# A change to a kernel

A Trainium2 kernel in raw Bass. Each change is traced through the code before it is run; then its result is given, and at the end why.

## The inputs

From the reference program:

~~~python
kernel_name = 'mk_decoder_postln_d2_seqx_r8_702ef8'
~~~

The reference program's inputs, by name, type and shape:

~~~text
x: float32 [16, 100, 128]
ctx_1024: float32 [16, 1444, 128]
_lenS2: int32 [16]
L0_attn_decay: float32 [128]
L0_attn_Wr: float32 [128, 128]
L0_attn_br: float32 [128]
L0_attn_Wg: float32 [128, 128]
L0_attn_bg: float32 [128]
L0_attn_Wo: float32 [128, 128]
L0_attn_bo: float32 [128]
L0_attn_ln_w: float32 [128]
L0_attn_ln_b: float32 [128]
L0_xattn_Wq: float32 [128, 1024]
L0_xattn_Wk: float32 [128, 1024]
L0_xattn_Wv: float32 [128, 1024]
L0_xattn_Wo: float32 [1024, 128]
L0_xattn_q_norm_w: float32 [64]
L0_xattn_k_norm_w: float32 [64]
L0_ffn_router_weight: float32 [8, 128]
L0_ffn_router_bias: float32 [8]
L0_ffn_gate_up_proj: float32 [8, 128, 512]
L0_ffn_gate_up_bias: float32 [8, 512]
L0_ffn_down_proj: float32 [8, 256, 128]
L0_ffn_down_bias: float32 [8, 128]
L1_attn_Wq: float32 [128, 128]
L1_attn_bq: float32 [128]
L1_attn_Wk: float32 [128, 128]
L1_attn_bk: float32 [128]
L1_attn_Wv: float32 [128, 128]
L1_attn_bv: float32 [128]
L1_attn_Wo: float32 [128, 128]
L1_attn_bo: float32 [128]
L1_xattn_Wq: float32 [16, 128, 8]
L1_xattn_bq: float32 [16, 8]
L1_xattn_Wk: float32 [16, 128, 8]
L1_xattn_bk: float32 [16, 8]
L1_xattn_Wv: float32 [16, 128, 8]
L1_xattn_bv: float32 [16, 8]
L1_xattn_Wo: float32 [128, 128]
L1_xattn_bo: float32 [128]
L1_ffn_gate_w: float32 [128, 8]
L1_ffn_gate_b: float32 [8]
L1_ffn_W1: float32 [8, 128, 512]
L1_ffn_b1: float32 [8, 512]
L1_ffn_W2: float32 [8, 512, 128]
L1_ffn_b2: float32 [8, 128]
~~~

## The kernel

This version passes the check below. Parts that the changes do not touch are left out, as marked.

~~~python
from contextlib import ExitStack
import concourse.bass as bass
from concourse import mybir
ALU = mybir.AluOpType
ACT = mybir.ActivationFunctionType
F32 = mybir.dt.float32
BF16 = mybir.dt.bfloat16
F32R = mybir.dt.float32r
I32 = mybir.dt.int32
AX_X = mybir.AxisListType.X
B, L, D = 16, 100, 128
T = B * L
S = 1444
CH = 12
# ... lines 15 to 22 left out
STACK = 3 * 4 * HD1
# ... lines 24 to 29 left out
def off(c):
    return SP_FULL * c + min(c, S % CH)
class Net:
# ... lines 33 to 42 left out
    def ps(self, name, n=1):
        return self.ctx.enter_context(self.nc.psum_tensor(name, [128, n, 512], F32))
# ... lines 45 to 49 left out
def norm_tokens(nc, tag, k, x, xT=None, gain=None, shift=None, out=None):
    with Net(nc) as n:
# ... lines 52 to 55 left out
        turned = n.ps(f"{tag}_turned", 4)
# ... lines 57 to 120 left out
def recurrence(nc, k, x_steps, hidden, pairs, parts):
    with Net(nc) as n:
# ... lines 123 to 128 left out
        zp = n.ps("zp", 4)
        pred = n.ps("pred", 2)
# ... lines 131 to 214 left out
def opening(nc, k, hidden, y, x, xT, wkT, wvT, wo, wkq, wvo, parts, kss):
    GROUPS, N = 4, 4 * L
    with Net(nc) as n:
# ... lines 218 to 232 left out
        hid = n.ps("open_hid", 2)
        turned = n.ps("open_turned", 2)
        prod = n.ps("open_prod", 2)
        wprod = n.ps("open_wvo", 2)
# ... lines 237 to 257 left out
        def _(pe):
# ... lines 259 to 264 left out
            def turn(v, g):
# ... lines 266 to 292 left out
            def key_norm(s):
# ... lines 294 to 299 left out
                at, heads = slice(off(c), off(c) + rows(c)), slice(512 * (s % 2), 512 * (s % 2) + 512)
# ... lines 301 to 308 left out
            turn(0, 0)
            key_norm(0)
            project(0)
            turn(0, 1)
            key_norm(1)
            project(1)
            turn(0, 2)
            key_norm(2)
            project(2)
            turn(0, 3)
# ... lines 319 to 321 left out
            for g in range(GROUPS):
                turn(1, g)
# ... lines 324 to 451 left out
def project_add(nc, k, tag, inT, weight, bias_row, x):
    with Net(nc) as n:
        prod = n.ps(f"{tag}_prod", 4)
# ... lines 455 to 474 left out
def cross_attention_0(nc, k, ctxT_d, ctxN_d, x, xT, wq, wkq, wvo, ctx_in, ctx_high, ctx_low, wk_high, wk_low, kss, ahead):
    NS = 2 * CH
    with Net(nc) as n:
# ... lines 478 to 498 left out
        ring = n.ps("ring", 4)
        pvb = n.ps("pvb", 2)
        knb = n.ps("knb", 1)
        qb = n.ps("qb", 1)
# ... lines 503 to 525 left out
        s_exp = n.sem("s_exp")
# ... lines 527 to 541 left out
        def unit(b, i):
            if isinstance(b, int) and b == B - 1 and i >= OUT:
                return UNITS * B + i - OUT
            if isinstance(b, int) and b == B:
                return UNITS * B + 2 + i
            return UNITS * (b + 1) + i - QUERIES
        def twice(b, i):
            return 5 if isinstance(b, int) and b == -1 and i == OUT - 1 else 1
# ... lines 550 to 552 left out
        def with_done(j, s):
            return 1 + DONE if isinstance(j, int) and j == 0 and s == DONE else 1
        before = [("q", QUERIES), ("q", QUERIES + 1)] + [("k", s) for s in range(DONE, DONE + 8)]
# ... lines 556 to 560 left out
        def norm_bank(j, s):
            return pvb if isinstance(j, int) and j == 0 and s % 2 else knb
# ... lines 563 to 593 left out
        def _(pe):
            def key_norm_unit(j, u, s):
                c = s // 2
                if not (isinstance(j, int) and j == 0):
# ... lines 598 to 600 left out
                at, heads = slice(off(c), off(c) + rows(c)), slice(512 * (s % 2), 512 * (s % 2) + 512)
# ... lines 602 to 605 left out
            def qbank(b, i):
                if not (isinstance(b, int) and b == -1 and i == QUERIES):
# ... lines 608 to 628 left out
            def out_unit(b, i, half, done):
                qbank(b, i)
                pe.wait_ge(s_oraw, done)
                for a in range(4):
                    h = 4 * (i % 2) + a
                    t = pe.matmul(qb[0:L, 0, a * D:(a + 1) * D], oraw[:, h * L:(h + 1) * L], wvo[:, 8 * half + h, :],
                                  start=True, stop=True)
                t.then_inc(s_qunit, 1)
            def slot(b, i):
                if not (isinstance(b, int) and b == 0 and i < 2):
                    pe.wait_ge(s_free, ITEMS * b + i - 1)
                return 2 * (i % 2)
            def den_item(b, i, half, done):
                r = slot(b, i)
                pe.wait_ge(s_acc, done)
                for h in range(8):
                    t = pe.matmul(ring[0:L, r, h:h + 1], acc[half][:, h * L:(h + 1) * L],
                                  k["ones"][0:SP_MAX, 0:1], start=True, stop=True)
                t.then_inc(s_item, 1)
            def score(b, u, s):
                half, c = s // CH, s % CH
                if c == 0:
                    pe.wait_ge(s_qfree, unit(b - 1, ABSORBS + (4 if half else 2)))
                r = slot(b, item_of[s])
                for a in range(2):
                    at = slice(off(c), off(c) + rows(c))
                    heads = slice(half * HALF + a * 4 * L, half * HALF + (a + 1) * 4 * L)
                    dst = ring[0:rows(c), r + a, 0:4 * L]
# ... lines 657 to 659 left out
                t.then_inc(s_item, 2 if isinstance(b, int) and b == 0 and s == TAIL_STEP - 1 else 1)
            def weigh(b, u, s):
                c = s % CH
                if c == 0 and not (isinstance(b, int) and b == 0 and s == 0):
                    pe.wait_ge(s_oraw, 2 * b + s // CH)
                pe.wait_ge(s_exp, NS * b + s + 1)
                for a in range(2):
                    t = pe.matmul(pvb[:, a, 0:4 * L], ctxN[u][0:rows(c), c, :],
# ... lines 668 to 711 left out
        def _(act):
            def keep_high(j, u):
                act.wait_ge(s_ctx_in, 16 * j)
                if not (isinstance(j, int) and j < 2):
                    act.wait_ge(s_free, ITEMS * (j - 1))
                act.activation(ctx_high[u][:, :], ctx_in[:, :], ACT.Copy).then_inc(s_ctx_high, 1)
# ... lines 718 to 721 left out
            def square(j, s):
                r = rows(s // 2)
                act.wait_ge(s_kn, NS * j + s + 1)
                if not (isinstance(j, int) and j == 0 and s < DONE + 2):
# ... lines 726 to 735 left out
            def batch(b, u, nth, prep=True, tail=True):
                for s in range(NS):
# ... lines 738 to 744 left out
                    act.activation(p[s % 4][0:r, :], p[s % 4][0:r, :], ACT.Exp,
                                   bias=bias[u][0:r, c:c + 1]).then_inc(s_exp, 1)
                    for i in norms_at[s][1:] if prep else []:
                        square(b + 1, i)
                    if prep and s == 0:
                        keep_high(b + 1, 1 - u)
# ... lines 751 to 766 left out
        def _(pool):
# ... lines 768 to 771 left out
            def take_tokens(j):
                if not (isinstance(j, int) and j == 0):
# ... lines 774 to 778 left out
            def batch(b, u, nth, prep=True, tail=True):
                for s in range(NS):
                    half, c = s // CH, s % CH
# ... lines 782 to 790 left out
                    if c == 1:
                        if not (isinstance(b, int) and b == 0):
                            pool.wait_ge(s_item, ITEMS * b + TAIL_ITEM + 1 if half else ITEMS * (b - 1) + DEN_ITEM + 1)
                        pool.wait_ge(s_exp, NS * b + s + 1)
                        pool.tensor_tensor(acc[half][0:r, :], p[(s - 1) % 4][0:r, :], p[s % 4][0:r, :],
                                           ALU.add).then_inc(s_acc, 2)
                    else:
                        pool.wait_ge(s_exp, NS * b + s + 1)
                        pool.wait_ge(s_acc, NS * b + s)
                        pool.tensor_tensor(acc[half][0:r, :], acc[half][0:r, :], p[s % 4][0:r, :],
# ... lines 801 to 805 left out
        def _(dve):
# ... lines 807 to 831 left out
            def take_absorbed(b, u, i):
                heads = slice(4 * L * (i - ABSORBS), 4 * L * (i - ABSORBS + 1))
# ... lines 834 to 836 left out
            def add_out(b, i, to, half, den):
# ... lines 838 to 841 left out
                for a in range(4):
# ... lines 843 to 845 left out
                    t = dve.scalar_tensor_tensor(out=xb, in0=qb[0:L, 0, a * D:(a + 1) * D],
                                                 scalar=rden[:, half, h:h + 1], in1=xb,
# ... lines 848 to 852 left out
            def scale_scores(b, u, s):
                half, c = s // CH, s % CH
# ... lines 855 to 858 left out
                if not (isinstance(b, int) and b == 0 and s < 4):
                    dve.wait_ge(s_pv, NS * b + s - 3)
                    dve.wait_ge(s_acc, NS * b + s - 3)
                scale = krs[u][0:r, c, 8 * half:8 * half + 8].rearrange("p (a h) -> p a h", a=2)
                dve.tensor_tensor(p[s % 4][0:r, :].rearrange("p (a h l) -> p a h l", a=2, h=4),
                                  ring[0:r, 2 * (i % 2):2 * (i % 2) + 2, 0:4 * L].rearrange("p a (h l) -> p a h l", h=4),
                                  scale.unsqueeze(3).to_broadcast([r, 2, 4, L]), ALU.mult)\
                   .then_inc(s_free, 2 if isinstance(b, int) and b == 0 and s == TAIL_STEP - 1 else 1)
            def take_bias(j, u):
                if not (isinstance(j, int) and j < 2):
                    dve.wait_ge(s_exp, NS * (j - 1))
                dve.tensor_scalar(bias[u][:, :], k["mask_bias"][:, bass.ds(j, 1), :].rearrange("p b c -> p (b c)"),
                                  0.0, None, ALU.add).then_inc(s_bias, 1)
            def take_sums(b, half):
                dve.wait_ge(s_pv, NS * b + CH * (half + 1))
                dve.tensor_copy(oraw[:, :].rearrange("p (a n) -> p a n", a=2), pvb[:, :, 0:4 * L]).then_inc(s_oraw, 1)
            def take_softmax_sums(b, i, half):
                dve.wait_ge(s_item, ITEMS * b + i + 1)
                dve.reciprocal(rden[:, half, :], ring[0:L, 2 * (i % 2), 0:8]).then_inc(s_free, 1)
# ... lines 878 to 930 left out
def mixture(nc, tag, k, x, xT, w_up, b_up, w_down, b_downT, router, r_row, gated, out=None):
# ... lines 932 to 936 left out
    with Net(nc) as n:
# ... lines 938 to 950 left out
        wide = n.ps(f"{tag}_wide", 1)
        turned = n.ps(f"{tag}_turned", 1)
        down = n.ps(f"{tag}_down", 2)
        banks = n.ps(f"{tag}_banks", 4)
# ... lines 955 to 984 left out
        s_turn = k["mix_sems"]["turn"]
        s_add = k["mix_sems"]["add"]
        U = chunks * E
        SLOTS = 4 // products
# ... lines 989 to 1004 left out
        def tokens_of(g):
            return slice(g * N, (g + 1) * N)
        def lagged(g, e):
            return (g, e) if e >= 0 else (g - 1, E + e)
        def first(g, e=0, m=1):
            return isinstance(g, int) and g == 0 and e < m
        @block.tensor
        def _(pe):
# ... lines 1013 to 1036 left out
            def spread(g, e):
                if not first(g, e):
# ... lines 1039 to 1041 left out
            def ups(g, e):
                if isinstance(g, int) and e % 2 == 0:
                    pe.wait_ge(s_wl, e // 2 + 1)
                for j in range(chunks):
                    u = chunks * e + j
                    if not first(g, u, SLOTS):
                        if gated:
                            pe.wait_ge(s_gate, U * g + u + 1 - SLOTS)
                            pe.wait_ge(s_up, U * g + u + 1 - SLOTS)
                        else:
                            pe.wait_ge(s_hid, U * g + u + 1 - SLOTS)
                    for v in range(products):
                        dst = banks[:, products * (u % SLOTS) + v, 0:N]
                        at = slice((v * chunks + j) * D, (v * chunks + j + 1) * D)
# ... lines 1056 to 1060 left out
            def downs(g, e):
                pe.wait_ge(s_hid, E * g + e + 1 if gated else U * g + chunks * (e + 1))
                if not first(g, e, 2):
# ... lines 1064 to 1068 left out
            def turn(g):
                pe.wait_ge(s_total, (E - 1) * (g + 1))
                if not first(g):
# ... lines 1072 to 1108 left out
            def group(g):
                for e in range(E):
                    spread(g, e)
                    ups(g, e)
                    if e == LAG:
                        turn(g - 1)
# ... lines 1115 to 1118 left out
            turn(3)
        def take_shares(act, g, e):
            act.wait_ge(s_wide, E * g + e + 1)
            if not first(g, e, BUFS):
                act.wait_ge(s_part, E * g + e + 1 - BUFS)
            act.activation(share[e % BUFS][:, :], wide[:, 0, 0:N], ACT.Copy).then_inc(s_share, 1)
        def weigh(dve, g, e):
            dve.wait_ge(s_down, E * g + e + 1)
            dve.wait_ge(s_share, E * g + e + 1)
            if e == 0 and not first(g):
                dve.wait_ge(s_turn, g)
            if e == 1 and not first(g):
# ... lines 1131 to 1140 left out
        def add_up(pool, g, e):
            pool.wait_ge(s_part, E * g + e + 1)
            if not first(g, e, 2):
# ... lines 1144 to 1258 left out
        if gated:
# ... lines 1260 to 1262 left out
            def _(act):
                def take_ups(g, e):
                    if not first(g, e, 2):
# ... lines 1266 to 1320 left out
            def _(dve):
                def clip_gate(g, e, j):
                    dve.wait_ge(s_mm, U * g + 2 * e + j + 1)
                    if j == 0 and not first(g, e, 2):
# ... lines 1325 to 1331 left out
                def join(g, e):
                    dve.wait_ge(s_glu, E * g + e + 1)
                    dve.wait_ge(s_clip, E * g + e + 1)
                    if not first(g, e, BUFS):
# ... lines 1336 to 1338 left out
                def clip(g, e):
                    clip_gate(g, e, 0)
                    if not first(g, e):
# ... lines 1342 to 1368 left out
        else:
            @block.scalar
            def _(act):
                def hide(g, e):
                    for j in range(chunks):
                        act.wait_ge(s_mm, U * g + chunks * e + j + 1)
                        if not first(g, e, 2):
# ... lines 1376 to 1452 left out
def linear_attention(nc, k, x, xT):
    W = D + 1
    WO = D + HEADS
    with Net(nc) as n:
# ... lines 1457 to 1465 left out
        banks = n.ps("la_banks", 8)
# ... lines 1467 to 1494 left out
            pe.wait_ge(s_qe, 8)
            for b in range(B):
                t = pe.matmul(banks[:, b // 3, (b % 3) * W:(b % 3 + 1) * W], kf[:, b, :], v1[:, b, :],
                              start=True, stop=True)
                if b % 3 == 2 or b == B - 1:
                    t.then_inc(s_kvm, 1)
            for b in range(B):
                if b % 3 == 0:
                    pe.wait_ge(s_kve, min(b + 3, B))
                t = pe.matmul(banks[0:L, b // 3, (b % 3) * WO:(b % 3 + 1) * WO], qT[:, b * L:(b + 1) * L],
                              kv[:, b, :], start=True, stop=True)
                if b % 3 == 2 or b == B - 1:
                    t.then_inc(s_o, 1)
            for b in range(B):
                if b % 4 == 0:
                    pe.wait_ge(s_oe, 6)
                t = pe.transpose(banks[:, b // 4, (b % 4) * L:(b % 4 + 1) * L], o[:, b, :], k["ident"][0:L, 0:L])
                if b % 4 == 3:
                    t.then_inc(s_turn, 1)
        @block.scalar
        def _(act):
            for g in range(4):
                act.wait_ge(s_qe, 2 * g + 2)
                act.activation(qlow[:, 4 * g * L:4 * (g + 1) * L], qlow[:, 4 * g * L:4 * (g + 1) * L],
                               ACT.Exp).then_inc(s_qx, 1)
            act.wait_ge(s_f, 1)
            act.activation(klow[:, :, :], klow[:, :, :], ACT.Exp).then_inc(s_kx, 1)
            for g in range(4):
                act.wait_ge(s_turn, g + 1)
                act.activation(xT[:, 4 * g * L:4 * (g + 1) * L], banks[:, g, 0:4 * L], ACT.Copy).then_inc(s_te, 1)
        @block.vector
        def _(dve):
            dve.memset(v1[:, :, D:W], 1.0).then_inc(s_one, 1)
            for g in range(4):
                cols = slice(4 * g * L, 4 * (g + 1) * L)
                dve.wait_ge(s_q, g + 1)
                dve.tensor_scalar(qT[:, cols], banks[:, g, 0:4 * L], k["bq1"][:, 0:1], 0.0, ALU.add,
                                  ALU.max).then_inc(s_qe, 1)
                dve.tensor_scalar(qlow[:, cols], banks[:, g, 0:4 * L], k["bq1"][:, 0:1], 0.0, ALU.add,
                                  ALU.min).then_inc(s_qe, 1)
            for r in range(B // 2):
                dve.wait_ge(s_kvp, r + 1)
                bank = banks[0:L, 4 + r % 4, :].rearrange("l (b m) -> l b m", b=2)
                dve.tensor_tensor(kf[:, 2 * r:2 * r + 2, :], bank[:, :, 0:D],
                                  k["bk1_row"][:, :].unsqueeze(1).to_broadcast([L, 2, D]), ALU.add).then_inc(s_ke, 1)
                dve.tensor_tensor(v1[:, 2 * r:2 * r + 2, 0:D], bank[:, :, D:2 * D],
                                  k["bv1_row"][:, :].unsqueeze(1).to_broadcast([L, 2, D]), ALU.add).then_inc(s_ke, 1)
            dve.wait_ge(s_ke, B)
            dve.tensor_scalar(klow[:, :, :], kf[:, :, :], 0.0, None, ALU.min).then_inc(s_f, 1)
            for g in range(4):
                cols = slice(4 * g * L, 4 * (g + 1) * L)
                dve.wait_ge(s_qx, g + 1)
                dve.tensor_tensor(qT[:, cols], qT[:, cols], qlow[:, cols], ALU.add).then_inc(s_one, 1)
            dve.wait_ge(s_kx, 1)
            dve.scalar_tensor_tensor(out=kf[:, :, :].rearrange("l b d -> l (b d)"),
                                     in0=kf[:, :, :].rearrange("l b d -> l (b d)"), scalar=0.0,
                                     in1=klow[:, :, :].rearrange("l b d -> l (b d)"),
                                     op0=ALU.max, op1=ALU.add).then_inc(s_f, 1)
            for b in range(B):
                dve.wait_ge(s_kvm, b // 3 + 1)
                m = banks[:, b // 3, (b % 3) * W:(b % 3 + 1) * W]
                dve.tensor_tensor(kv[:, b, 0:D], m[:, 0:D], k["same_head"][:, :], ALU.mult)
                dve.tensor_scalar(kv[:, b, D:WO], k["head_of"][:, :], m[:, D:W], None, ALU.mult).then_inc(s_kve, 1)
            for r in range(6):
                nb = min(3, B - 3 * r)
                dve.wait_ge(s_o, r + 1)
                src = banks[0:L, r, 0:nb * WO].rearrange("l (b m) -> l b m", b=nb)
                rows_ = slice(3 * r, 3 * r + nb)
                dve.tensor_scalar(nrm[:, rows_, :], src[:, :, D:WO], 1e-6, None, ALU.add).then_inc(s_one, 1)
                dve.wait_ge(s_one, 6 + 2 * r)
                dve.reciprocal(rnrm[:, rows_, :], nrm[:, rows_, :]).then_inc(s_one, 1)
                dve.wait_ge(s_one, 7 + 2 * r)
                for b in range(nb):
                    t = dve.tensor_tensor(o[:, 3 * r + b, :].rearrange("l (h d) -> l h d", h=HEADS),
                                          src[:, b, 0:D].rearrange("l (h d) -> l h d", h=HEADS),
                                          over_heads(rnrm[:, 3 * r + b, :], HD1), ALU.mult)
                t.then_inc(s_oe, 1)
# ... lines 1572 to 1577 stand in the diff
    THIRDS = [(off(0), off(4)), (off(4), off(8)), (off(8), S)]
    with Net(nc) as n:
        ctxT = [n.sb(f"c1_ctxT{u}", [D, S]) for u in range(2)]
        khigh = n.sb("c1_khigh", [D, S], F32R)
        klow = n.sb("c1_klow", [D, S], F32R)
        kstack = [n.sb(f"c1_kstack{u}", [D, 4, S], F32R) for u in range(2)]
        k16 = n.sb("c1_k16", [D, S], BF16)
        v = [n.sb(f"c1_v{u}", [SP_MAX, CH, HEADS, VW]) for u in range(2)]
        qT = n.sb("c1_qT", [D, L])
        qbias = n.sb("c1_qbias", [STACK, 4])
        qall = n.sb("c1_qall", [STACK, 4, L])
        qparts = n.sb("c1_qparts", [STACK, 4, L], F32R)
        qstack = [n.sb(f"c1_qstack{u}", [STACK + 1, TILES * D], F32R) for u in range(2)]
        q16 = n.sb("c1_q16", [D, HEADS * L], BF16)
        mx = n.sb("c1_mx", [D, TILES, 3])
        negmx = n.sb("c1_negmx", [D, TILES])
        neg = n.sb("c1_neg", [TILES, D], F32R)
        p = [n.sb(f"c1_p{j}", [SP_MAX, HALF]) for j in range(4)]
        pvs = n.sb("c1_pvs", [D, 2, 2 * L])
# ... lines 1597 to 1604 stand in the diff
        s_ufree = n.sem("c1_s_ufree")
        s_ahead = n.sem("c1_s_ahead")
        s_high = n.sem("c1_s_high")
        s_k16 = n.sem("c1_s_k16")
        s_stack = n.sem("c1_s_stack")
        s_qhigh = n.sem("c1_s_qhigh")
        s_qlow = n.sem("c1_s_qlow")
        s_qstack = n.sem("c1_s_qstack")
        s_q16 = n.sem("c1_s_q16")
        s_neg = n.sem("c1_s_neg")
        s_row = n.sem("c1_s_row")
        s_score = n.sem("c1_s_score")
        s_exp = n.sem("c1_s_exp")
        s_pv = n.sem("c1_s_pv")
        s_take = n.sem("c1_s_take")
        s_fin = n.sem("c1_s_fin")
        s_one = n.sem("c1_s_one")
        s_ones = n.sem("c1_s_ones")
# ... lines 1623 to 1630 stand in the diff
        names = [name for s in range(NS) for name in plan.get(s, [])]
        place = {name: i for i, name in enumerate(names)}
        plan = {s: [place[name] for name in plan[s]] for s in plan}
        UNITS = len(names)
        QALL, QT, TURN = place["queries four"], place["queries"], place["turn maxima"]
        KEYS = {place[f"keys {j}"]: j for j in range(3)}
        VALUES = {place[f"values {j}"]: j for j in range(3)}
        MAXIMA = {place[f"maximum {j}"]: j for j in range(3 * TILES)}
        LAST_KEYS, LAST_MAXIMUM = place["keys 2"], place[f"maximum {3 * TILES - 1}"]
        TURN_SUMS, TURN_CAT, OUT = place["sums"], place["turn cat"], place["out"]
        TAIL = [TURN_SUMS, TURN_CAT, OUT]
        def unit(b, i):
            if isinstance(b, int) and b >= B - 1:
                return UNITS * B + len(TAIL) * (b - (B - 1)) + TAIL.index(i)
            return UNITS * (b + 1) + i
        def counts(b, i):
            if not (isinstance(b, int) and b <= 0):
                return 1
            return 2 if i + 1 in TAIL else 1
        first_plan = [i for i in range(UNITS) if i not in TAIL]
        block = n.ctx.enter_context(nc.Block())
        def batches(eng, batch):
            batch(0, 0, 1, tail=False)
            with eng.Fori(0, (B - 2) // 2) as i:
                batch(2 * i + 1, 1, i + 2)
                batch(2 * i + 2, 0, i + 2)
            batch(B - 1, 1, 0, prep=False)
        def planned(s, prep, tail):
            for i in plan.get(s, []):
                if tail if i in TAIL else prep:
                    yield i
        @block.sync
        def _(sp):
            for sem in k["mix_sems"].values():
                sp.sem_clear(sem)
            def load(b, u):
                sp.dma_start(ctxT[u][:, :], ctxT_d[bass.ds(b, 1), :, :].rearrange("b d s -> (b d) s"))\
                  .then_inc(s_ctx[u], 16)
            def stack_keys(b, u):
                sp.wait_ge(s_ufree, unit(b - 1, LAST_KEYS) + 1)
                for g in range(4):
                    for part, src in enumerate((khigh, khigh, klow)):
                        sp.dma_start(kstack[u][32 * part:32 * part + 32, g, :].bitcast(F32),
                                     src[32 * g:32 * g + 32, :].bitcast(F32)).then_inc(s_stack, 16)
            def send_row(b, u):
                sp.wait_ge(s_ufree, unit(b - 1, TURN) + 1)
                sp.dma_start(qstack[u][STACK:STACK + 1, :].bitcast(F32).rearrange("a (t p) -> a t p", t=TILES),
                             neg[:, :].bitcast(F32)).then_inc(s_row, 16)
            load(0, 0)
            load(1, 1)
            stack_keys(0, 0)
            for dst, src in ahead:
                sp.dma_start(dst, src).then_inc(s_ahead, 16)
            send_row(0, 0)
            with sp.Fori(0, (B - 2) // 2) as i:
                for u in range(2):
                    b = 2 * i + u
                    sp.wait_ge(s_unit, unit(b - 1, LAST_KEYS) + 1)
                    load(b + 2, u)
                    stack_keys(b + 1, 1 - u)
                    send_row(b + 1, 1 - u)
            stack_keys(B - 1, 1)
            send_row(B - 1, 1)
            sp.wait_ge(s_ahead, 16 * len(ahead))
        @block.tensor
        def _(pe):
            def do(b, u, i):
                before = unit(b, i)
                last = isinstance(b, int) and b >= B - 1
                if last:
                    pe.wait_ge(s_ufree, before)
                elif not (isinstance(b, int) and b == -1 and i < SLOTS):
                    pe.wait_ge(s_ufree, before + 1 - SLOTS)
                bank = i % SLOTS
                if i in KEYS:
                    lo, hi = THIRDS[KEYS[i]]
                    t = pe.matmul(aux[:, bank, 0:hi - lo], k["wk2"][:, :], ctxT[u][:, lo:hi], start=True, stop=True)
                elif i == QALL:
                    tokens = xT[:, bass.ds((b + 1) * L, L)]
                    for g in range(4):
                        t = pe.matmul(aux[0:STACK, bank, g * L:(g + 1) * L], k["wq2_thrice"][:, g, :], tokens,
                                      start=True, stop=True)
                elif i == QT:
                    t = pe.matmul(aux[:, bank, 0:L], k["wq2"][:, :], xT[:, bass.ds((b + 1) * L, L)],
                                  start=True, stop=True)
                elif i in VALUES:
                    for a in range(4):
                        c = 4 * VALUES[i] + a
                        t = pe.matmul(aux[0:rows(c), bank, a * D:(a + 1) * D], ctxT[u][:, off(c):off(c) + rows(c)],
                                      k["wv2"][:, :], start=True, stop=True)
                elif i == TURN_SUMS:
                    pe.wait_ge(s_take, 2 * b)
                    for j in range(4):
                        t = pe.transpose(aux[0:L, bank, j * D:(j + 1) * D],
                                         pvs[:, j // 2, (j % 2) * L:(j % 2 + 1) * L], k["ident"][:, :])
                elif i == TURN_CAT:
                    pe.wait_ge(s_ufree, unit(b, TURN_SUMS) + 1)
                    t = pe.transpose(aux[:, bank, 0:L], cat[:, :], k["ident"][0:L, 0:L])
                elif i == OUT:
                    pe.wait_ge(s_ufree, unit(b, TURN_CAT) + 1)
                    t = pe.matmul(aux[0:L, bank, 0:D], catT[:, :], k["wo2T"][:, :], start=True, stop=True)
                elif i in MAXIMA:
                    part, t_ = MAXIMA[i] // TILES, MAXIMA[i] % TILES
                    lo, hi = THIRDS[part]
                    if t_ == 0:
                        pe.wait_ge(s_k16, 3 * (b + 1) + part + 1)
                    if MAXIMA[i] == 0:
                        pe.wait_ge(s_q16, b + 2)
                    m = min(D, HEADS * L - t_ * D)
                    t = pe.matmul(aux[0:m, bank, 0:hi - lo], q16[:, t_ * D:t_ * D + m], k16[:, lo:hi],
                                  start=True, stop=True)
                else:
                    pe.wait_ge(s_neg, b + 2)
                    t = pe.transpose(aux[0:TILES, bank, 0:D], negmx[:, :], k["ident"][:, :])
                t.then_inc(s_unit, counts(b, i))
            def score(b, u, s):
                half, c = s // CH, s % CH
                r = rows(c)
                if s == 0:
# ... lines 1750 to 1771 stand in the diff
            def batch(b, u, nth, prep=True, tail=True):
                if prep:
# ... lines 1774 to 1780 stand in the diff
                    for i in units[first:first + 1]:
                        do(b, 1 - u, i)
                    for back in range(LAG + 1, LAG - 1, -1) if s % 2 else ():
                        if s >= back:
                            weigh(b, u, s - back)
                        elif tail:
                            weigh(b - 1, 1 - u, NS + s - back)
                    for i in units[first + 1:]:
                        do(b, 1 - u, i)
            pe.wait_ge(s_ctx[0], 16)
            for i in first_plan:
                do(-1, 0, i)
            pe.wait_ge(s_ones, 4)
            batches(pe, batch)
            for s in range(NS - LAG, NS):
                weigh(B - 1, 1, s)
            for i in TAIL:
                do(B, 0, i)
        @block.scalar
        def _(act):
            def keep_high(b, third):
                if third == 0 and not (isinstance(b, int) and b == -1):
                    act.wait_ge(s_stack, 12 * 16 * (b + 1))
                    act.wait_ge(s_k16, 3 * (b + 1))
                lo, hi = THIRDS[third]
                i = place[f"keys {third}"]
                act.wait_ge(s_unit, unit(b, i) + 1)
                act.activation(khigh[:, lo:hi], aux[:, i % SLOTS, 0:hi - lo], ACT.Identity,
                               bias=k["bk2"][:, 0:1]).then_inc(s_high, 1)
            def keep_high_queries(b):
                act.wait_ge(s_ufree, unit(b, QALL) + 1)
                if not (isinstance(b, int) and b == -1):
                    act.wait_ge(s_qstack, b + 1)
                act.activation(qparts[:, :, :], qall[:, :, :], ACT.Copy).then_inc(s_qhigh, 1)
            def narrow(b, third):
                if not (isinstance(b, int) and b == -1):
                    act.wait_ge(s_ufree, unit(b, 0))
                act.wait_ge(s_high, 3 * (b + 1) + third + 1)
                lo, hi = THIRDS[third]
                act.activation(k16[:, lo:hi], khigh[:, lo:hi].bitcast(F32), ACT.Copy).then_inc(s_k16, 1)
# ... lines 1821 to 1839 stand in the diff
                keep_high(-1, third)
                narrow(-1, third)
            batches(act, batch)
        @block.gpsimd
        def _(pool):
            def stack_queries(b, u):
                pool.wait_ge(s_ufree, unit(b, QT) + 1)
                if not (isinstance(b, int) and b == -1):
                    pool.wait_ge(s_neg, b + 1)
                pool.tensor_tensor(q16[:, :].rearrange("p (h l) -> p h l", h=HEADS), over_heads(k["head_of"][:, :], L),
                                   qT[:, :].unsqueeze(1).to_broadcast([D, HEADS, L]), ALU.mult).then_inc(s_q16, 1)
                pool.wait_ge(s_qhigh, b + 2)
                pool.wait_ge(s_q16, b + 2)
                low = slice(32, 64)
                pool.tensor_tensor(qparts[low, :, :], qall[low, :, :], qparts[low, :, :].bitcast(F32),
                                   ALU.subtract).then_inc(s_qlow, 1)
                pool.wait_ge(s_qlow, b + 2)
                for g in range(4):
                    t = pool.tensor_tensor(
                        qstack[u][0:STACK, 4 * g * L:4 * (g + 1) * L].rearrange("p (h l) -> p h l", h=4),
                        over_heads(k["head_in_four"][0:STACK, :], L),
                        qparts[:, g, :].bitcast(F32).unsqueeze(1).to_broadcast([STACK, 4, L]), ALU.mult)
                t.then_inc(s_qstack, 1)
            def batch(b, u, nth, prep=True, tail=True):
                if prep:
                    stack_queries(b, 1 - u)
            def set_ones(u):
                pool.memset(kstack[u][STACK:STACK + 1, :, :].bitcast(F32), 1.0).then_inc(s_ones, 1)
            def pad_values(u):
                pool.wait_ge(s_ones, u + 2)
                pool.memset(v[u][:, :, :, HD1:VW], 0.0).then_inc(s_pad, 1)
                pool.wait_ge(s_pad, u + 1)
                pool.memset(v[u][:, :, :, HD1:HD1 + 1], 1.0).then_inc(s_ones, 1)
            set_ones(0)
            pool.wait_ge(s_ones, 1)
            stack_queries(-1, 0)
            pool.wait_ge(s_qstack, 1)
            set_ones(1)
            pad_values(0)
            pad_values(1)
            batches(pool, batch)
        @block.vector
        def _(dve):
            def take(b, u, i):
                dve.wait_ge(s_unit, unit(b, i) + 1)
                bank = aux[:, i % SLOTS, :]
                j = b + 1
                if i in KEYS:
                    lo, hi = THIRDS[KEYS[i]]
                    dve.wait_ge(s_high, 3 * j + KEYS[i] + 1)
                    dve.scalar_tensor_tensor(out=klow[:, lo:hi], in0=bank[:, 0:hi - lo], scalar=k["bk2"][:, 0:1],
                                             in1=khigh[:, lo:hi].bitcast(F32), op0=ALU.add,
                                             op1=ALU.subtract).then_inc(s_ufree, counts(b, i))
                elif i == QALL:
                    if not (isinstance(b, int) and b == -1):
                        dve.wait_ge(s_qlow, j)
                    dve.scalar_tensor_tensor(out=qall[:, :, :], in0=bank[0:STACK, 0:4 * L].rearrange("p (g l) -> p g l", g=4),
                                             scalar=HD1 ** -0.5, in1=over_heads(qbias[:, :], L), op0=ALU.mult,
                                             op1=ALU.add).then_inc(s_ufree, 1)
                elif i == QT:
                    if not (isinstance(b, int) and b == -1):
                        dve.wait_ge(s_q16, j)
                    dve.tensor_scalar(qT[:, :], bank[:, 0:L], k["bq2"][:, 0:1], HD1 ** -0.5, ALU.add,
                                      ALU.mult).then_inc(s_ufree, 1)
                elif i in VALUES:
                    c = 4 * VALUES[i]
                    r = rows(c)
                    dve.tensor_tensor(v[u][0:r, c:c + 4, :, 0:HD1],
                                      bank[0:r, :].rearrange("p (c h d) -> p c h d", c=4, h=HEADS),
                                      bv_rows[0:r, :].rearrange("p (h d) -> p h d", h=HEADS).unsqueeze(1)
                                      .to_broadcast([r, 4, HEADS, HD1]), ALU.add).then_inc(s_ufree, counts(b, i))
                elif i == TURN_SUMS:
                    sums = bank[0:L, :].rearrange("l (a y q e) -> l a y q e", a=2, y=2, q=4)
                    parts = cat[:, :].rearrange("l (a q y d) -> l a q y d", a=2, q=4, y=2)
                    for y in range(2):
                        dve.reciprocal(rden[:, y, :, :], sums[:, :, y, :, VW * y + HD1]).then_inc(s_fin, 1)
                    for y in range(2):
                        dve.wait_ge(s_fin, 2 * (b - 1) + y + 1)
                        t = dve.tensor_tensor(parts[:, :, :, y, :], sums[:, :, y, :, VW * y:VW * y + HD1],
                                              rden[:, y, :, :].unsqueeze(3).to_broadcast([L, 2, 4, HD1]), ALU.mult)
                        if y:
                            t.then_inc(s_ufree, 1)
                        else:
                            t.then_inc(s_half, 1)
                elif i == TURN_CAT:
                    dve.tensor_copy(catT[:, :], bank[:, 0:L]).then_inc(s_ufree, 1)
                elif i == OUT:
                    xb = x[:, bass.ds(b - 1, 1), :].rearrange("l b d -> l (b d)")
                    dve.tensor_tensor(xb, xb, bank[0:L, 0:D], ALU.add).then_inc(s_ufree, 1)
                elif i in MAXIMA:
                    part, t_ = MAXIMA[i] // TILES, MAXIMA[i] % TILES
                    lo, hi = THIRDS[part]
                    m = min(D, HEADS * L - t_ * D)
                    dve.tensor_reduce(mx[0:m, t_, part:part + 1], bank[0:m, 0:hi - lo], AX_X,
                                      ALU.max).then_inc(s_ufree, counts(b, i))
                    if i == LAST_MAXIMUM:
                        dve.wait_ge(s_ufree, unit(b, i) + 1)
                        dve.tensor_reduce(negmx[:, :], mx[:, :, :], AX_X, ALU.max, negate=True).then_inc(s_neg, 1)
                else:
                    if not (isinstance(b, int) and b == -1):
                        dve.wait_ge(s_row, 16 * j)
# ... lines 1941 to 1947 stand in the diff
                        take_half(b - 1, 1)
                    if s == CH + LAG:
                        take_half(b, 0)
                    for i in planned(s, prep, tail):
                        take(b, 1 - u, i)
            dve.tensor_scalar(qbias[:, :], k["bq2_thrice"][:, :], HD1 ** -0.5, None, ALU.mult).then_inc(s_one, 1)
            dve.memset(mx[:, :, :], 0.0).then_inc(s_one, 1)
            dve.tensor_tensor(x[:, :, :], x[:, :, :], k["bo2_row"][:, :].unsqueeze(1).to_broadcast([L, B, D]),
                              ALU.add).then_inc(s_one, 1)
            dve.wait_ge(s_one, 3)
            for i in first_plan:
                take(-1, 0, i)
            batches(dve, batch)
            take_half(B - 1, 1)
            for i in TAIL:
                take(B, 0, i)
def decoder(nc, a, out):
    with Net(nc) as n:
        def load(name, shape, src=None, dt=F32):
            t = n.sb(name, shape, dt)
            pairs.append((t[tuple(slice(None) for _ in shape)], a[name] if src is None else src))
            return t
        def row(name, m):
            return load(name, [L if m != HD0 else SP_MAX, m], a[name].partition_broadcast(L if m != HD0 else SP_MAX))
        pairs = []
        k = {}
        k["norms"] = k["projects"] = 0
        k["norm_sems"] = [n.sem(f"s_{v}") for v in ("stats", "sd", "rstd", "normed", "turned", "evacuated", "out")]
        k["mix_sems"] = {v: n.sem(f"mix_{v}") for v in
                         ("stat", "sd_s", "rstd_s", "norm", "tokens", "xT", "xh", "xl", "wh", "wl", "const", "lg_s", "v",
                               "ex_s", "share_row", "shp", "st", "mm", "gate", "up", "hid_s",
                               "wide_s", "share", "down_s", "part", "total_s", "turn", "add",
                               "clip", "glu")}
        k["project_sems"] = [n.sem(f"s_{v}") for v in ("product", "bias", "sum")]
        k["ones"] = n.sb("ones", [D, D])
        k["eps"] = n.sb("eps", [D, 1])
        k["zero"] = n.sb("zero", [D, 1])
        k["mask_bias"] = n.sb("mask_bias", [SP_MAX, B, CH])
        x = load("x", [L, B, D])
        k["ident"] = load("ident", [D, D])
        k["row_of"] = load("row_of", [SP_MAX, CH])
        k["lens"] = load("lens", [SP_MAX, B], a["lens"].partition_broadcast(SP_MAX), I32)
        for name in ("ln_w", "ln_b", "qnw", "knw"):
            k[name] = load(name, [D, 1])
        for name in ("bq1", "bk2", "bq2"):
            k[name] = load(name, [D, 1])
        for name in ("bk1_row", "bv1_row", "bo1_row", "bo2_row"):
            k[name] = row(name, D)
        k["rank_row"] = row("rank_row", E)
        bv_rows = load("bv2_rows", [SP_MAX, D], a["bv2"].rearrange("d o -> (d o)").partition_broadcast(SP_MAX))
        k["pick"] = load("pick", [D, E])
        k["head_of"] = load("head_of", [D, HEADS])
        k["same_head"] = load("same_head", [D, D])
        k["head_in_four"] = load("head_in_four", [D, 4])
        k["wkv1"] = load("wkv1", [D, 2 * D])
        for name in ("wq1", "wo1", "wq2", "wk2", "wv2", "wo2T"):
            k[name] = load(name, [D, D])
        k["wq2_thrice"] = load("wq2_thrice", [D, 4, STACK])
        k["bq2_thrice"] = load("bq2_thrice", [STACK, 4])
        k["qnw_row"] = row("qnw_row", HD0)
        k["knw_row"] = row("knw_row", HD0)
        k["bo0_row"] = row("bo0_row", D)
        k["woT0"] = load("woT0", [D, D])
        xT = n.sb("xT", [D, T])
        def expert_weights(n2, i, width, chunks):
            w_up = n2.sb(f"w_up{i}", [D, E, width])
            b_up = n2.sb(f"b_up{i}", [D, E, 4])
            w_down = n2.sb(f"w_down{i}", [D, E, chunks, D])
            b_downT = n2.sb(f"b_downT{i}", [D, E])
            router = n2.sb(f"router{i}", [D, E])
            r_row = n2.sb(f"router_row{i}", [L, E])
            return (w_up, b_up, w_down, b_downT, router, r_row), [
                (w_up[:, :, :], a[f"w_up{i}"]), (b_up[:, :, :], a[f"b_up{i}"]),
                (w_down[:, :, :, :], a[f"w_down{i}"]), (b_downT[:, :], a[f"b_downT{i}"]),
                (router[:, :], a[f"router{i}"]), (r_row[:, :], a[f"router_row{i}"].partition_broadcast(L))]
        with Net(nc) as n2:
            tiles, ahead = expert_weights(n2, 0, 2 * I0, 2)
            with Net(nc) as n3:
# ... lines 2026 to 2031 left out
                with Net(nc) as n4:
# ... lines 2033 to 2039 left out
                    first = [(x_steps[:, :, :], a["x_steps"])]
                    for name in ("wgT", "wrT", "decay", "bg", "br"):
                        k[name] = n4.sb(name, [D, 1] if name in ("decay", "bg", "br") else [D, D])
                        first.append((k[name][:, :], a[name]))
# ... lines 2044 to 2046 left out
                    load_first(nc, k, first)
# ... lines 2048 to 2140 left out
~~~

## The check

Each version is built for the chip and then run in the instruction-level simulator with its race detector on. The run must end, and the outputs must be finite and agree with the reference within bounds. A version can fail by a data race, a semaphore race, a deadlock, NaN or inf, wrong values, a read of memory that it has not written, or a refusal by the build. The simulator fills memory that was never written with NaN and refuses most reads of bytes that still belong to an earlier tile.

## Change 1, to the kernel above

~~~diff
--- before.py
+++ after.py
@@ -1572,6 +1572,8 @@
 def cross_attention_1(nc, k, ctxT_d, x, xT, bv_rows, ahead):
     NS = 2 * CH
     SLOTS = 3
+    RING = 4
+    SUMS = [slice(256 * half, 256 * half + 2 * L) for half in range(2)]
     LAG = 2
     VW = 16
     TILES = -(-HEADS * L // D)
@@ -1597,8 +1599,8 @@
         rden = n.sb("c1_rden", [L, 2, 2, 4])
         cat = n.sb("c1_cat", [L, D])
         catT = n.sb("c1_catT", [D, L])
-        ring = n.ps("c1_ring", SLOTS)
-        pvb = n.ps("c1_pvb", 2)
+        ring = n.ps("c1_ring", RING)
+        pvb = n.ps("c1_pvb", 1)
         aux = n.ps("c1_aux", SLOTS)
         s_ctx = [n.sem(f"c1_s_ctx{u}") for u in range(2)]
         s_unit = n.sem("c1_s_unit")
@@ -1623,8 +1625,8 @@
         s_pad = n.sem("c1_s_pad")
         s_half = n.sem("c1_s_half")
         plan = {0: ["queries four", "queries"], 1: ["keys 0", "values 0"], 2: ["values 1", "sums"],
-                3: ["keys 1"], 4: ["turn cat"], 5: ["values 2"], 6: ["out"], 8: ["keys 2"], 22: ["turn maxima"]}
-        MAXIMA_BY = [0, 0, 0, 1, 3, 4, 6, 8, 9, 12, 14, 16, 19, 21, 23, 25, 27, 30, 32, 34, 37, 39]
+                3: ["keys 1"], 4: ["turn cat"], 5: ["values 2"], 6: ["out"], 8: ["keys 2"], 21: ["turn maxima"]}
+        MAXIMA_BY = [0, 0, 0, 1, 3, 4, 6, 9, 10, 12, 15, 17, 20, 22, 24, 27, 29, 32, 34, 37, 39]
         for i in range(3 * TILES):
             step = [at for at, by in enumerate(MAXIMA_BY) if by <= i][-1] + 1
             plan.setdefault(step, []).append(f"maximum {i}")
@@ -1750,22 +1752,22 @@
                     pe.wait_ge(s_row, 16 * (b + 1))
                     pe.wait_ge(s_stack, 12 * 16 * (b + 1))
                     pe.wait_ge(s_qstack, b + 1)
-                if not (isinstance(b, int) and b == 0 and s == 0):
-                    pe.wait_ge(s_exp, 2 * (NS * b + s) - 1)
                 for a in range(2):
                     g, i = 2 * half + a, 2 * s + a
-                    t = pe.matmul(ring[0:r, i % SLOTS, 0:4 * L], kstack[u][0:STACK + 1, g, off(c):off(c) + r],
+                    if not (isinstance(b, int) and b == 0 and s < 2):
+                        pe.wait_ge(s_exp, 2 * (NS * b + s) + a + 1 - RING)
+                    t = pe.matmul(ring[0:r, i % RING, 0:4 * L], kstack[u][0:STACK + 1, g, off(c):off(c) + r],
                                   qstack[u][:, 4 * g * L:4 * (g + 1) * L], start=True, stop=True)
                 t.then_inc(s_score, 1)
             def weigh(b, u, s):
                 half, c = s // CH, s % CH
                 r = rows(c)
-                if c == 0 and not (isinstance(b, int) and b == 0):
-                    pe.wait_ge(s_take, 2 * b + half - 1)
+                if c == 0 and not (isinstance(b, int) and b == 0 and half == 0):
+                    pe.wait_ge(s_take, 2 * b + half)
                 pe.wait_ge(s_exp, 2 * (NS * b + s + 1))
                 for q in range(4):
                     h = 8 * half + 2 * q
-                    t = pe.matmul(pvb[32 * q:32 * q + 32, half, 0:2 * L],
+                    t = pe.matmul(pvb[32 * q:32 * q + 32, 0, SUMS[half]],
                                   v[u][0:r, c, h:h + 2, :].rearrange("p h e -> p (h e)"),
                                   p[s % 4][0:r, q * 2 * L:(q + 1) * 2 * L], start=(c == 0), stop=(c == CH - 1))
                 t.then_inc(s_pv, 1)
@@ -1774,7 +1776,7 @@
                     pe.wait_ge(s_ctx[1 - u], 16 * nth)
                 for s in range(NS):
                     units = list(planned(s, prep, tail))
-                    first = max(0, len(units) - 2)
+                    first = max(1 if units and units[0] in KEYS else 0, len(units) - 2)
                     for i in units[:first]:
                         do(b, 1 - u, i)
                     score(b, u, s)
@@ -1821,19 +1823,19 @@
             def batch(b, u, nth, prep=True, tail=True):
                 for s in range(NS):
                     r = rows(s % CH)
+                    for third in range(3):
+                        if prep and place[f"keys {third}"] in plan.get(s, []):
+                            keep_high(b, third)
                     if not (isinstance(b, int) and b == 0 and s < 4):
                         act.wait_ge(s_pv, NS * b + s - 3)
                     act.wait_ge(s_score, NS * b + s + 1)
                     for a in range(2):
-                        act.activation(p[s % 4][0:r, a * 4 * L:(a + 1) * 4 * L], ring[0:r, (2 * s + a) % SLOTS, 0:4 * L],
+                        act.activation(p[s % 4][0:r, a * 4 * L:(a + 1) * 4 * L], ring[0:r, (2 * s + a) % RING, 0:4 * L],
                                        ACT.Exp).then_inc(s_exp, 1)
-                    if prep and s == 0:
+                    if prep and s == 2:
                         keep_high_queries(b)
                     for third in range(3):
-                        i = place[f"keys {third}"]
-                        if prep and i in plan.get(s, []):
-                            keep_high(b, third)
-                        if prep and i in plan.get(s - 1, []):
+                        if prep and place[f"keys {third}"] in plan.get(s - 1, []):
                             narrow(b, third)
             keep_high_queries(-1)
             for third in range(3):
@@ -1941,7 +1943,7 @@
                     dve.tensor_copy(neg[:, :], bank[0:TILES, 0:D]).then_inc(s_ufree, 1)
             def take_half(b, half):
                 dve.wait_ge(s_pv, NS * b + CH * (half + 1))
-                dve.tensor_copy(pvs[:, half, :], pvb[:, half, 0:2 * L]).then_inc(s_take, 1)
+                dve.tensor_copy(pvs[:, half, :], pvb[:, 0, SUMS[half]]).then_inc(s_take, 1)
             def batch(b, u, nth, prep=True, tail=True):
                 for s in range(NS):
                     if s == LAG and tail:
~~~

### Trace

1. Hunks in order.
- Constants: `RING = 4` and `SUMS` (columns 0:2L and 256:256+2L) are added.
- PSUM: ring goes 3 to 4 banks, `pvb` 2 to 1, aux stays 3.
- Plan: "turn maxima" moves from step 22 to 21, and `MAXIMA_BY` has 21 entries.
- `score`: per-a wait on `s_exp`, index mod RING.
- `weigh`: wait on `s_take`, output columns `SUMS[half]` of bank 0.
- PE batch: `first` is at least 1 when a keys unit leads.
- ACT: `keep_high` moves ahead of the exps, `keep_high_queries` moves to step 2, and ring is indexed mod RING.
- DVE: `take_half` reads `SUMS[half]`.

2. PSUM space: 4+1+3 = 8 banks, the whole of the 8. SUMS[1] is 256:456, inside 512 fp32. Ring writes 400 columns. All fit.

3. Ring reuse. Global index G = 2(24b+s)+a, bank G%4. 48 is a multiple of 4, so `i % RING` with i = 2s+a carries over batches. The previous user is G-4, whose exp brings `s_exp` to G-3. The wait is `2 * (NS * b + s) + a + 1 - RING` = G-3. At b=0, s=2, a=0 it waits for 1, the exp of item 0. At b=1, s=0 it waits for 45, the exp of item 44. The unwaited items are 0..3, which fill four fresh banks. ACT reads `(2 * s + a) % RING`, the same bank. An ACT read and a PE write never share a bank at once, so that collision is closed.

4. Can PE write half 1 while DVE reads half 0 in the one `pvb` bank? That would be a collision even on disjoint columns. `weigh` at c=0 waits `2 * b + half`. For b=0, half 1 it waits 1, given by `take_half(0, 0)`. For b=1, half 0 it waits 2, given by `take_half(0, 1)`. For b=15, half 1 it waits 31. The reader waits `s_pv` at NS*b+CH*(half+1), which is the last write of its half, and PE writes nothing more to the bank until the take. PE and DVE strictly alternate.

5. Written-bits. The Trainium skill (PSUM page) says a first matmul clears bits over the whole bank for the quadrants it writes. Half 1's `start=(c == 0)` therefore clears half 0's bits. By then half 0 has had c=11 and been copied, and only bits go, not data. The four q groups sit in different quadrants. Half 0 of the next batch likewise starts after half 1 is finished. No sum is open across a clear.

6. Does the tighter `s_take` wait make a cycle? PE weighs at odd steps: step 13 does 10 and 11, step 15 does 12 and 13. DVE's `take_half(b, 0)` stands at step 14 and needs weigh 11, from PE step 13. Before it DVE takes only units of steps up to 13, which PE has issued or issues without needing the take; maximum 21 follows weigh 11 in PE's stream and waits only for `s_ufree`. At the batch turn: step 1 weighs 22 and 23, DVE takes at step 2, PE weighs 0 at step 3. Order holds. At the end, `take_half(B - 1, 1)` follows the final weighs.

7. Maxima plan. HEADS is taken as 16 (h = 8*half+2q), so TILES = 13 and there are 39 maxima. Steps: 0→3; 1,2→4; 3→5; 4,5→6; 6..8→7; 9→8; 10,11→9; 12..14→10; ... 34..36→19; 37,38→20. TURN at 21 comes after the last maximum. UNITS = 12+39 = 51, a multiple of 3, so aux banks carry over. Tail indices: sums 5, turn cat 8, out 13. `counts` gives 2 for i = 4 (values 1), 7 (maximum 0) and 12 (maximum 3), and each of those take branches uses `counts(b, i)`. Part 1 begins with maximum 13 at step 10, and its narrow is at ACT step 4. Part 2 begins with 26 at step 15, narrow at step 9.

8. PE unit order. Keys lead plan[1], plan[3] and plan[8], each with one companion: `first` = 1, so keys go ahead of the score. With `units` empty, `first` is 0. At step 10 three maxima give `first` = 1. With prep=False, step 2 holds only sums and `first` is 0. Every unit is still issued exactly once in index order.

9. ACT now blocks in `keep_high` before exp s. Step 1: it needs keys 0, which PE issues before score(1) with `s_ufree` at the end of the previous batch's units; DVE gets there without exp 1. `s_stack` at 192(b+1) is already required by score(b, 0). Step 3: keys 1 (index 6) needs values 0 taken; DVE takes keys 0 after ACT's step 1, then values 0. PE passes sums in step 2 with `s_take` 2b, which rests on weighs 22 and 23, hence on old exps. Step 8: PE comes there needing exps up to 6. No cycle.

10. Queries at ACT step 2: the wait is for QALL taken (DVE step 0) and `s_qstack` b+1. Maximum 0, at PE step 3 after score(3), needs `s_q16` b+2, which the pool raises before waiting on `s_qhigh`, and `s_k16` from narrow 0 at ACT step 2. Exp 2 needs only score(2) and weigh 22, both earlier. Exp 4 needs weigh 0, after maximum 0 in PE order, and nothing that maximum 0 waits on needs exp 4. Closed.

11. Reuse hazards from the moved pieces.
- `qstack[1-u]` is rewritten after `s_qhigh` b+2, now behind exp 2 of batch b, hence behind all scores of b-1.
- `kstack[1-u]` is rewritten after keys 2 is taken, which is behind ACT step 8.
- Values 0 is now issued before weighs 22 and 23: it causes writes to v chunks 0..3, while those weighs read chunks 10 and 11, so the bytes are disjoint. Chunks 8..11 are rewritten at step 5, behind them.
- Aux banks: DVE reads keys after `s_high`, so ACT and DVE do not read one bank together. PE rewrites only after `s_ufree`.
- `k16` third 0 is overwritten after `s_ufree` reaches `unit(b, 0)`, when the old maxima are taken.
- `negmx` is complete before TURN by `s_neg` b+2, and the copy to `neg` still waits `s_row`.

12. Weighing. The riskiest new access is PE's half 1 write in the bank DVE reads for half 0; `pe.wait_ge(s_take, 2 * b + half)` closes it. The next risk, a cycle through `keep_high` ahead of the exps, is closed: the keys unit rests on exps that ACT has already done. Lines 738 to 744 and others left out belong to other functions. No fault was found, and the forecast is a pass.

Verdict before the run: it passes the check (chance of passing: 91 in 100).

### Result

The version passed the check. It also gave the right result on a Trainium2 chip.

## Why change 1 passed

A near version failed with a data race:

~~~text
PsumBankConflict: PSUM bank conflict (core 0): PE WRITE(c1_pvb) and the earlier DVE READ(c1_pvb) both use PSUM bank 4, partitions 0-31, and nothing orders them: the earlier instruction is DVE instruction #3103 and engine PE is only synchronized with DVE instructions through #3101.
Prior Instruction I-11893 : DVE TensorCopy wait:S[c1_s_pv]>=372 out=[dt.float32@c1_pvs_set:[[400, 128], [1, 200]]] in=[dt.float32@c1_pvb_set:[[512, 128], [1, 200]]]  update:S[c1_s_take]++1
[cut]
~~~

From that version to this one:

~~~diff
--- before.py
+++ after.py
@@ -1763,6 +1763,6 @@
                 half, c = s // CH, s % CH
                 r = rows(c)
-                if c == 0 and not (isinstance(b, int) and b == 0):
-                    pe.wait_ge(s_take, 2 * b + half - 1)
+                if c == 0 and not (isinstance(b, int) and b == 0 and half == 0):
+                    pe.wait_ge(s_take, 2 * b + half)
                 pe.wait_ge(s_exp, 2 * (NS * b + s + 1))
                 for q in range(4):
~~~

The change puts both halves' sums in one PSUM bank: `pvb` shrinks to one bank and `SUMS[half]` picks columns. PE's first write of half 1 therefore shares a bank and its quadrants with DVE's copy of half 0, though the columns differ. The PSUM skill page makes bank × quadrant the unit of collision. `pe.wait_ge(s_take, 2 * b + half)` keeps the two apart.

The near version waits `2 * b + half - 1`. Its message names a DVE TensorCopy with `c1_s_pv` >= 372 = 24*15 + 12, which is `take_half(15, 0)`. That copy raises `s_take` to 31, but the near wait for b=15, half 1 asks only for 30, already met by `take_half(14, 1)`. The shown version asks for 31.

Batches with prep were covered indirectly. At step 15, maximum 25 is issued before weigh 12 and waits on `s_ufree` until maximum 22 is taken, which DVE does after `take_half(b, 0)`. With `prep=False` at b=15 no such unit exists, which fits the message naming the last batch.

A cycle from the stricter wait is excluded: weighs 10 and 11 are issued at PE step 13, and DVE's take at step 14 needs no later PE work.

The trace in hindsight. Step 4 decided it: it asked about PE and DVE in the one bank and reached 31 for b=15, half 1, the value the near version lacks. Step 5 closed the bit clearing, step 6 the deadlock. Step 9 has one false count, "PE comes there needing exps up to 6": before keys 2 at step 8, PE has done score(7), whose last wait is 12 within the batch, and weighs 4 and 5, so exps only up to step 5. The conclusion holds, more easily. The pass settles, for the simulator, the doubts over `keep_high` ahead of the exps and the moved values 0; the chip run gave the right result too. Step 7 rested on `HEADS`, whose definition is left out; it took 16 from the printed head slices in `weigh`.

To carry over. When accumulators from separate PSUM banks are merged into one, recount each writer's wait against the reader of the other half, even on disjoint columns. Do it also for the last batch, where prep units that ordered the engines by accident are gone.
